# A change to a kernel

A Trainium2 kernel in Tile. Each change is traced through the code before it is run; then its result is given, and at the end why.

## The kernel

This version passes the check below. Parts that the changes do not touch are left out, as marked.

~~~python
from contextlib import ExitStack
import concourse.bass as bass
import concourse.tile as tile
from concourse import mybir
from concourse._compat import with_exitstack
from concourse.masks import make_identity
F32 = mybir.dt.float32
BF16 = mybir.dt.bfloat16
I32 = mybir.dt.int32
U16 = mybir.dt.uint16
AF = mybir.ActivationFunctionType
ALU = mybir.AluOpType
PSUM = bass.MemoryType.PSUM
DRAM = bass.MemoryType.DRAM
P = 128
EPS = 1e-5
GRP = 52
SUB = 4
RUNS = 4
RED = 8
@with_exitstack
def general_path(
# ... lines 23 to 39 left out
):
    nc = tc.nc
    N, D = x.shape
    H = w1aT.shape[1]
    E = src.shape[0]
    NT = E // P
    NB = N // P + 1
    assert E % P == 0 and N % P != 0 and 2 * D == P and H == P
    NS = -(-(NT + NB) // (RUNS * RED)) * RUNS * RED
    RUN = NS // RUNS
    NPAD = NS - NT
    W = D + 2
    const = ctx.enter_context(tc.tile_pool(name="const", bufs=1))
    dram = ctx.enter_context(tc.tile_pool(name="dram", bufs=1, space=DRAM))
    rows = dram.tile([P * NS, W], F32, name="rows")
    sums = dram.tile([P * NS, D + 1], F32, name="sums")
    by_edge = ctx.enter_context(ExitStack())
    ep = by_edge.enter_context(tc.tile_pool(name="edge", bufs=1))
    src_i = ep.tile([P, NT], I32, name="src_i")
    nc.sync.dma_start(src_i, src.rearrange("(p t) -> p t", p=P))
    dst_i = ep.tile([P, NT], I32, name="dst_i")
    nc.scalar.dma_start(dst_i, dst.rearrange("(p t) -> p t", p=P))
    ident = const.tile([P, P], F32, name="ident")
    make_identity(nc, ident)
    iota_i = const.tile([P, P], I32, name="iota_i")
    nc.gpsimd.iota(iota_i, pattern=[[1, P]], base=0, channel_multiplier=0)
    iota = const.tile([P, P], F32, name="iota")
    nc.vector.tensor_copy(iota, iota_i)
    diff_i = const.tile([P, P], I32, name="diff_i")
    nc.gpsimd.iota(diff_i, pattern=[[1, P]], base=0, channel_multiplier=-1)
    before = const.tile([P, P], F32, name="before")
    nc.vector.tensor_scalar(before, diff_i, 0.0, None, op0=ALU.is_gt)
    ones = const.tile([P, P], F32, name="ones")
    nc.vector.memset(ones, 1.0)
    part_i = const.tile([P, 1], I32, name="part_i")
    nc.gpsimd.iota(part_i, pattern=[[0, 1]], base=0, channel_multiplier=NS)
    q = ep.tile([P, NPAD], F32, name="q")
    nc.gpsimd.iota(q, pattern=[[P, NPAD]], base=0, channel_multiplier=1, allow_small_or_imprecise_dtypes=True)
    t_f = ep.tile([P, NS], F32, name="t_f")
    nc.gpsimd.iota(t_f, pattern=[[1, NS]], base=0, channel_multiplier=0, allow_small_or_imprecise_dtypes=True)
    padrow = const.tile([P, W], F32, name="padrow")
    nc.vector.memset(padrow, 0.0)
    nc.vector.memset(padrow[:, D + 1 : D + 2], -1.0)
    eps = const.tile([P, 1], F32, name="eps")
    nc.vector.memset(eps, EPS)
    def load(ap, name):
        t = const.tile(list(ap.shape), F32, name=name)
        nc.scalar.dma_start(t, ap)
        return t
    def column(ap, name):
        t = const.tile([ap.shape[0], 1], F32, name=name)
        nc.scalar.dma_start(t, ap.rearrange("(p o) -> p o", o=1))
        return t
    def row(ap, name):
        t = const.tile([P, ap.shape[0]], F32, name=name)
        nc.scalar.dma_start(t, bass.AP(tensor=ap.tensor, offset=ap.offset, ap=[[0, P], [1, ap.shape[0]]]))
        return t
# ... lines 97 to 102 left out
    ahead = 2
    assert NT % GRP == 0 and GRP % SUB == 0
    mp = by_edge.enter_context(tc.tile_pool(name="msg", bufs=ahead + 1))
    edge_v = edge.rearrange("(p t) f -> p t f", p=P)
    msgs = {}
    def loads(g):
        msg = mp.tile([P, GRP, 2 * D], F32, name="msg")
        msgs[g] = msg
        nc.sync.dma_start(msg[:, :, D:], edge_v[:, g * GRP : (g + 1) * GRP, :])
        for k in range(GRP):
            t = g * GRP + k
            nc.gpsimd.indirect_dma_start(
                out=msg[:, k, :D],
                out_offset=None,
                in_=x,
                in_offset=bass.IndirectOffsetOnAxis(ap=dst_i[:, t : t + 1], axis=0),
            )
    for g in range(min(ahead, ngrp)):
        loads(g)
    hi = ep.tile([P, NT], BF16, name="hi")
    aux = ep.tile([P, NT, 2], F32, name="aux")
    rowidx = ep.tile([P, NT], I32, name="rowidx")
    padidx = ep.tile([P, NPAD], I32, name="padidx")
    keep = const.tile([P, NS], F32, name="keep")
    lastidx = const.tile([P, NB], I32, name="lastidx")
    cross = const.tile([P, RUNS - 1, NB], F32, name="cross")
    running = [const.tile([P, NB], F32, name=f"running{i}") for i in range(2)]
    def to_rows(idx, slot_i, n, pool):
        a = pool.tile([P, n], I32, name="slot_lo")
        nc.vector.tensor_scalar(a, slot_i, P - 1, None, op0=ALU.bitwise_and)
        b = pool.tile([P, n], I32, name="slot_hi")
        nc.vector.tensor_scalar(b, slot_i, 7, None, op0=ALU.arith_shift_right)
        nc.vector.scalar_tensor_tensor(idx, a, float(NS), b, op0=ALU.mult, op1=ALU.add)
    with tc.tile_pool(name="sort", bufs=1) as sp, tc.tile_pool(name="sort_ps", bufs=1, space=PSUM) as spp:
        tmp_i = sp.tile([P, NT], I32, name="tmp_i")
        nc.vector.tensor_scalar(tmp_i, src_i, 7, None, op0=ALU.arith_shift_right)
        nc.vector.tensor_copy(hi, tmp_i)
        lo_i = sp.tile([P, NT], I32, name="lo_i")
        nc.vector.tensor_scalar(lo_i, src_i, P - 1, None, op0=ALU.bitwise_and)
        nc.vector.memset(aux[:, :, 0], 1.0)
        nc.scalar.copy(aux[:, :, 1], lo_i)
        cnt = sp.tile([P, NB], F32, name="cnt")
        mask0 = sp.tile([P, NT], BF16, name="mask0")
        for b in range(NB):
            nc.vector.tensor_scalar(
                mask0, hi, float(b), None, op0=ALU.is_equal, op1=ALU.add, accum_out=cnt[:, b : b + 1]
            )
        ps = spp.tile([P, 2, NB], F32, name="cnt_ps")
        nc.tensor.matmul(ps[:, 0, :], before, cnt, start=True, stop=True)
        nc.tensor.matmul(ps[:, 1, :], ones, cnt, start=True, stop=True)
        total = sp.tile([P, NB], F32, name="total")
        nc.vector.tensor_copy(total, ps[:, 1, :])
        tiles_i = sp.tile([P, NB], I32, name="tiles_i")
        nc.vector.tensor_scalar(tiles_i, total, 1.0, float(P - 1), op0=ALU.max, op1=ALU.add)
        tiles_s = sp.tile([P, NB], I32, name="tiles_s")
        nc.vector.tensor_scalar(tiles_s, tiles_i, 7, None, op0=ALU.arith_shift_right)
        tiles = sp.tile([P, NB], F32, name="tiles")
        nc.vector.tensor_copy(tiles, tiles_s)
        ends = sp.tile([P, NB], F32, name="ends")
        nc.vector.tensor_tensor_scan(ends, ones[:, :NB], tiles, 0.0, op0=ALU.mult, op1=ALU.add)
        starts = sp.tile([P, NB], F32, name="starts")
# ... lines 164 to 166 left out
        last = sp.tile([P, NB], F32, name="last")
        nc.vector.tensor_scalar(last, ends, -1.0, None, op0=ALU.add)
        part_f = sp.tile([P, 1], F32, name="part_f")
        nc.vector.tensor_copy(part_f, part_i)
        nc.vector.tensor_scalar(lastidx, last, part_f, None, op0=ALU.add)
        pads = sp.tile([P, NB], F32, name="pads")
        nc.vector.scalar_tensor_tensor(pads, tiles, float(P), total, op0=ALU.mult, op1=ALU.subtract)
        padend = sp.tile([P, NB], F32, name="padend")
        nc.vector.tensor_tensor_scan(padend, ones[:, :NB], pads, 0.0, op0=ALU.mult, op1=ALU.add)
        padstart = sp.tile([P, NB], F32, name="padstart")
        nc.vector.tensor_sub(padstart, padend, pads)
        pslot = sp.tile([P, NPAD], F32, name="pslot")
        nc.vector.tensor_copy(pslot, q)
        pedge = sp.tile([P, NPAD], F32, name="pedge")
# ... lines 181 to 185 left out
        pslot_i = sp.tile([P, NPAD], I32, name="pslot_i")
# ... lines 187 to 200 left out
    CH = min(8, ngrp)
    with (
        tc.tile_pool(name="slot", bufs=2) as slp,
        tc.tile_pool(name="slot1", bufs=1) as slp1,
        tc.tile_pool(name="orow", bufs=2) as op,
        tc.tile_pool(name="ew", bufs=3) as ew,
        tc.tile_pool(name="eps", bufs=2, space=PSUM) as eps_p,
    ):
        one16 = slp1.tile([P, CH * GRP], U16, name="one16")
        nc.vector.memset(one16, 1)
        state = {"i": 0}
        def slots(c0, c1):
# ... lines 213 to 215 left out
            slot = slp1.tile([P, n], F32, name="slot", padded_shape=[P, CH * GRP])
            for b in range(NB):
                mask = slp.tile([P, n], U16, name="mask", padded_shape=[P, CH * GRP])
                nc.vector.tensor_scalar(mask, hi[:, c0:c1], float(b), None, op0=ALU.is_equal)
                scan = slp.tile([P, n], F32, name="scan", padded_shape=[P, CH * GRP])
                nc.vector.tensor_tensor_scan(
# ... lines 222 to 229 left out
            slot_i = slp1.tile([P, n], I32, name="slot_i", padded_shape=[P, CH * GRP])
            nc.vector.tensor_copy(slot_i, slot)
            to_rows(rowidx[:, c0:c1], slot_i, n, slp1)
        def scatter(idx, data):
            s = nc.gpsimd.indirect_dma_start(
                out=rows,
                out_offset=bass.IndirectOffsetOnAxis(ap=idx, axis=0),
                in_=data,
                in_offset=None,
            )
            tc.declare_no_dep(s.ins, group="slots", reason="each slot is written once")
            tc.add_to_no_dep_group("slots", s.ins)
        def edges(g):
            msg = msgs.pop(g)
            orow = op.tile([P, GRP, W], F32, name="orow")
            nc.scalar.copy(orow[:, :, D:], aux[:, g * GRP : (g + 1) * GRP, :])
            for k0 in range(0, GRP, SUB):
                tr = eps_p.tile([P, SUB * P], F32, name="tr")
                for j in range(SUB):
                    nc.tensor.transpose(tr[:, j * P : (j + 1) * P], msg[:, k0 + j, :], ident)
                mT = ew.tile([P, SUB * P], F32, name="mT")
                nc.vector.tensor_copy(mT, tr)
                p1 = eps_p.tile([P, SUB * P], F32, name="p1")
                nc.tensor.matmul(p1, w1a_t, mT, start=True, stop=True)
                h1 = ew.tile([P, SUB * P], F32, name="h1")
                nc.scalar.activation(h1, p1, AF.Relu, bias=b1a_t)
                p2 = eps_p.tile([P, SUB, D], F32, name="p2")
# ... lines 257 to 272 left out
        for g in range(ngrp):
            if g in chunks and g != firsts[-1]:
                slots(*chunks[firsts[firsts.index(g) + 1]])
            if g + ahead < ngrp:
# ... lines 277 to 281 left out
    NF = N // P
    REM = N - NF * P
    np_ = ctx.enter_context(tc.tile_pool(name="node", bufs=1))
    zin = np_.tile([P, NB, 2 * D], F32, name="zin")
# ... lines 286 to 288 left out
    agg = np_.tile([P, NB, D + 1], F32, name="agg")
    ends_at = np_.tile([P, RUNS, D + 1], F32, name="ends_at")
    rows_v = rows.rearrange("(p r t) f -> p r t f", p=P, r=RUNS)
    sums_v = sums.rearrange("(p r t) f -> p r t f", p=P, r=RUNS)
    with (
        tc.tile_pool(name="rd", bufs=3) as rp,
        tc.tile_pool(name="rd_ps", bufs=6, space=PSUM) as rpp,
    ):
        was = None
        for t0 in range(0, RUN, RED):
            rt = rp.tile([P, RUNS, RED, W], F32, name="rt")
            nc.sync.dma_start(rt, rows_v[:, :, t0 : t0 + RED, :])
            oh = rp.tile([P, RUNS, RED, P], F32, name="oh")
# ... lines 302 to 307 left out
            acc = rp.tile([P, RUNS, RED, D + 1], F32, name="acc")
            for j in range(RED):
                ps = rpp.tile([P, RUNS, D + 1], F32, name="sum_ps")
# ... lines 311 to 324 left out
    with (
        tc.tile_pool(name="node1", bufs=1) as n1,
        tc.tile_pool(name="nw", bufs=3) as nw,
        tc.tile_pool(name="nw_ps", bufs=2, space=PSUM) as nps,
    ):
# ... lines 330 to 336 left out
        for r in range(RUNS - 1):
            part = n1.tile([P, NB, D + 1], F32, name="part")
# ... lines 339 to 345 left out
        xb = n1.tile([P, NB, D], F32, name="xb")
        nc.vector.tensor_add(xb, zin[:, :, :D], br_t[:, None, :].to_broadcast([P, NB, D]))
        rc = n1.tile([P, NB], F32, name="rc")
        y = n1.tile([P, NB, D], F32, name="y")
        mv = n1.tile([P, NB, 2], F32, name="mv")
        for b0 in range(0, NB, SUB):
            n = min(SUB, NB - b0)
            bs = slice(b0, b0 + n)
            nc.vector.tensor_scalar(rc[:, bs], agg[:, bs, D], 1.0, None, op0=ALU.max)
            nc.vector.reciprocal(rc[:, bs], rc[:, bs])
            nc.vector.tensor_tensor(
                zin[:, bs, D:], agg[:, bs, :D], rc[:, bs, None].to_broadcast([P, n, D]), op=ALU.mult
            )
            tr = nps.tile([P, SUB * P], F32, name="ntr")
            for j in range(n):
                nc.tensor.transpose(tr[:, j * P : (j + 1) * P], zin[:, b0 + j, :], ident)
            zT = nw.tile([P, SUB * P], F32, name="zT")
            nc.vector.tensor_copy(zT[:, : n * P], tr[:, : n * P])
            p1 = nps.tile([P, SUB * P], F32, name="np1")
            nc.tensor.matmul(p1[:, : n * P], w2a_t, zT[:, : n * P], start=True, stop=True)
            z1 = nw.tile([P, SUB * P], F32, name="z1")
            nc.scalar.activation(z1[:, : n * P], p1[:, : n * P], AF.Relu, bias=b2a_t)
            p2 = nps.tile([D, SUB * P], F32, name="np2")
            nc.tensor.matmul(p2[:, : n * P], w2b_t, z1[:, : n * P], start=True, stop=True)
            z2 = nw.tile([D, SUB * P], F32, name="z2")
            nc.scalar.activation(z2[:, : n * P], p2[:, : n * P], AF.Identity, bias=b2b_t)
            p3 = nps.tile([P, SUB, D], F32, name="np3")
            for j in range(n):
                js = slice(j * P, (j + 1) * P)
                nc.tensor.matmul(p3[:, j, :], z2[:, js], wrz_t, start=True, stop=False)
                nc.tensor.matmul(p3[:, j, :], zT[:D, js], wrx_t, start=False, stop=True)
            nc.vector.tensor_add(y[:, bs, :], p3[:, :n, :], xb[:, bs, :])
            st = nw.tile([P, SUB, 6], F32, name="st")
            for j in range(n):
                nc.vector.bn_stats(st[:, j, :], y[:, b0 + j, :])
                nc.vector.bn_aggr(mv[:, b0 + j, :], st[:, j, :])
        rstd = n1.tile([P, NB], F32, name="rstd")
        nc.scalar.activation(rstd, mv[:, :, 1], AF.Sqrt, bias=eps)
        nc.vector.reciprocal(rstd, rstd)
        for b in range(NB):
            nc.vector.tensor_scalar(
                y[:, b, :], y[:, b, :], mv[:, b, 0:1], rstd[:, b : b + 1], op0=ALU.subtract, op1=ALU.mult
            )
        nc.sync.dma_start(out[: NF * P].rearrange("(b p) f -> p b f", p=P), y[:, :NF, :])
        nc.sync.dma_start(out[NF * P :], y[:REM, NF, :])
NG = 13
WIN = 64
STEP = 77
EPOCHS = (82, 17, 14, 7, 4)
NEAR = 8
Y_AHEAD = 32
HEAD = 117
FULL = (4, 8, 12, 16, 18)
BIG = 2.0**20
LATE = 4
BUFS = 3
RD = 6
SUMS, TILES = 3, 14
SEG = 9
PRE = 6
ROWS, EDGES, READS = 5, 4, 9
SPREAD = 4.8
EARLY = 14
CLEAR = 4
LEAD = 2
FAR = -1000.0
def order_of(ngr):
    return [i * STEP % ngr for i in range(ngr)]
@with_exitstack
def fast_path(
    ctx: ExitStack,
    tc: tile.TileContext,
    flag: bass.AP,
    xT: bass.AP,
    srcT: bass.AP,
    dst: bass.AP,
    first: bass.AP,
    edgeT: bass.AP,
    w1b: bass.AP,
    w2b: bass.AP,
    w1aT: bass.AP,
    b1a: bass.AP,
    w1bT: bass.AP,
    b1b: bass.AP,
    w2aT: bass.AP,
    b2a: bass.AP,
    w2bT: bass.AP,
# ... lines 433 to 436 left out
):
    nc = tc.nc
    D, N = xT.shape
    H = w1aT.shape[1]
    NT = srcT.shape[1]
    E = NT * P
    NB = N // P + 1
    NGR = NT // NG
    REM = N - (NB - 1) * P
    NE = len(EPOCHS)
    W = H + 2
    BLK = NG
    HALF = -(-NB // 2)
    T = BLK + 1
    order = order_of(NGR)
    assert NT % NG == 0 and NGR == sum(EPOCHS) and HEAD % BLK == 0 and sorted(order) == list(range(NGR))
    class Epoch:
        pass
    class Step:
        def __init__(self, epoch, at, lo, hi):
            self.epoch, self.at, self.lo, self.hi = epoch, at, lo, hi
    def by_bin(of_bin, of_rest):
        return [of_bin] * (NB - 1) + [of_rest]
    def edges_of(b, n):
        nodes = min(N, (b + 1) * P) - b * P
        mean = n * BLK * P * nodes * (1 / N - 1 / E)
        return nodes, mean, SPREAD * mean**0.5
    def low_of(b, n):
        _, mean, dev = edges_of(b, n)
        return max(0, int(mean - dev)) // P
    epochs, at_blk = [], 0
    for e, n in enumerate(EPOCHS):
        ep_ = Epoch()
        ep_.first, ep_.end = at_blk, at_blk + n
        at_blk += n
        taken = order[ep_.first : ep_.end]
        def top_of(b):
            nodes, mean, dev = edges_of(b, n)
            own = [
                min((g + 1) * N / NGR, b * P + nodes) - max(g * N / NGR, b * P)
                for g in taken
            ]
            own = sum(v for v in own if v > 0)
            rest = E % N if b == NB - 1 and NGR - 1 in taken else 0
            return -(-int(mean + own + rest + dev + 2 * SPREAD) // P)
        ep_.cap = by_bin(max(top_of(b) for b in range(NB - 1)), top_of(NB - 1))
        ep_.low = by_bin(low_of(0, n), low_of(NB - 1, n))
        ep_.steps, lo = [], by_bin(0, 0)
        for t in FULL if e == 0 else ():
            at = next(k for k in range(n) if low_of(0, k) >= t)
            hi_ = by_bin(t, low_of(NB - 1, at))
            ep_.steps.append(Step(ep_, at, lo, hi_))
            lo = hi_
        assert all(a <= b for a, b in zip(lo, ep_.low))
        ep_.steps.append(Step(ep_, ep_.end, lo, ep_.cap))
        epochs.append(ep_)
    steps = [st for ep_ in epochs for st in ep_.steps]
    PADT = max(c - l for ep_ in epochs[:BUFS] for c, l in zip(ep_.cap, ep_.low))
    STRIDE = max(epochs[0].cap) * P
    for e, ep_ in enumerate(epochs[BUFS:]):
        assert all(a >= b for a, b in zip(epochs[e % BUFS].cap, ep_.cap))
    const = ctx.enter_context(tc.tile_pool(name="fconst", bufs=1))
    dram = ctx.enter_context(tc.tile_pool(name="fdram", bufs=1, space=DRAM))
    buffers = [dram.tile([NB * STRIDE, W], F32, name=f"rows{i}") for i in range(BUFS)]
    for e, ep_ in enumerate(epochs):
        ep_.rows = buffers[e % BUFS]
    relt = dram.tile([NGR, NG * P], BF16, name="relt")
    ytab = dram.tile([NB * P, H], F32, name="ytab")
    by_edge = ctx.enter_context(ExitStack())
    ep = by_edge.enter_context(tc.tile_pool(name="fedge", bufs=1))
    base_i = const.tile([1, NGR], I32, name="base_i")
    nc.sync.dma_start(base_i, first.rearrange("(o g) -> o g", o=1))
    rt_all = ep.tile([P, READS, RD * W], F32, name="rt")
    rts = [rt_all[:, i, :].rearrange("p (t f) -> p t f", f=W) for i in range(READS)]
    def lent(i, n):
        return rt_all.rearrange("p i f -> p (i f)")[:, i : i + n]
    src_i = lent(0, NT).bitcast(I32)
    nc.sync.dma_start(src_i[:, :HEAD], srcT[:, :HEAD])
    near_i = const.tile([P, NEAR], I32, name="near_i")
    nc.sync.dma_start(near_i[D:, :], first[:NEAR].rearrange("(o g) -> o g", o=1).to_broadcast([WIN, NEAR]))
    def load(ap, name):
        t = const.tile(list(ap.shape), F32, name=name)
        nc.sync.dma_start(t, ap)
        return t
    def column(ap, name):
        t = const.tile([ap.shape[0], 1], F32, name=name)
        nc.sync.dma_start(t, ap.rearrange("(p o) -> p o", o=1))
        return t
    w1x_t = const.tile([D + 1, H], F32, name="w1x_t")
    nc.scalar.dma_start(w1x_t[:D, :], w1aT[:D])
    nc.scalar.dma_start(w1x_t[D:, :], b1a.rearrange("(o p) -> o p", o=1))
    MV = 4
    mvs = const.tile([P, MV, H], F32, name="mv")
    nc.scalar.dma_start(mvs[:D], w1aT[D:, None, :].to_broadcast([D, MV, H]))
    mv = [mvs[:, i, :] for i in range(MV)]
    zT = const.tile([P, NB * P], F32, name="zT")
    near = lent(2 * NT + NG * P * 3 // 2, NEAR * WIN).rearrange("p (g w) -> p g w", w=WIN)
    nc.vector.memset(zT[:D, N:], 0.0)
    iota_i = const.tile([P, P], I32, name="iota_i")
    nc.gpsimd.iota(iota_i, pattern=[[1, P]], base=0, channel_multiplier=0)
    diff_i = const.tile([P, P], I32, name="diff_i")
    nc.gpsimd.iota(diff_i, pattern=[[1, P]], base=0, channel_multiplier=-1)
    eye_b = const.tile([P, P], F32, name="eye_b")
    nc.vector.tensor_scalar(eye_b, diff_i, 0.0, BIG, op0=ALU.is_equal, op1=ALU.mult)
    ones = const.tile([P, P], F32, name="ones")
    nc.vector.memset(ones, 1.0)
    part_i = const.tile([P, 1], I32, name="part_i")
    nc.gpsimd.iota(part_i, pattern=[[0, 1]], base=0, channel_multiplier=1)
    part_f = const.tile([P, 1], F32, name="part_f")
    nc.vector.tensor_copy(part_f, part_i)
    nc.gpsimd.memset(near[: D + 1], 1.0)
    for e, ep_ in enumerate(epochs):
        ep_.tot = const.tile([P, 2 * HALF], F32, name=f"tot{e}")
    win_i = const.tile([1, NGR], I32, name="win_i")
    nc.vector.tensor_scalar(win_i, base_i, float(N - WIN), None, op0=ALU.min)
    hi = ep.tile([P, NT], BF16, name="hi")
    lo = ep.tile([P, NT], BF16, name="lo")
    rowidx = ep.tile([P, NT], I32, name="rowidx")
    def bins(c0, c1):
        tmp_i = lent(NT, NT)[:, c0:c1].bitcast(I32)
        nc.vector.tensor_scalar(tmp_i, src_i[:, c0:c1], 7, None, op0=ALU.arith_shift_right)
        nc.vector.tensor_copy(hi[:, c0:c1], tmp_i)
        nc.vector.tensor_scalar(tmp_i, src_i[:, c0:c1], P - 1, None, op0=ALU.bitwise_and)
        nc.scalar.copy(lo[:, c0:c1], tmp_i)
    ident = const.tile([P, P], F32, name="ident")
    make_identity(nc, ident)
    padrow = const.tile([P, PADT * W], F32, name="padrow")
    nc.gpsimd.memset(padrow, 0.0)
    eps = const.tile([P, 1], F32, name="eps")
    nc.gpsimd.memset(eps, EPS)
    part = const.tile([P, NB, H + 1], F32, name="part")
    with (
        tc.tile_pool(name="orow", bufs=1) as op,
        tc.tile_pool(name="oh", bufs=3) as ohp,
        tc.tile_pool(name="node", bufs=4) as nodep,
        tc.tile_pool(name="cps", bufs=1, space=PSUM) as cpp,
        tc.tile_pool(name="slotp", bufs=1, space=PSUM) as slpp,
        tc.tile_pool(name="sps", bufs=2, space=PSUM) as spp,
        tc.tile_pool(name="hps", bufs=3, space=PSUM) as hp,
    ):
        by_slot = ctx.enter_context(ExitStack())
        rp = by_slot.enter_context(tc.tile_pool(name="rhs", bufs=1))
        slp = by_slot.enter_context(tc.tile_pool(name="slot", bufs=2))
        slp1 = by_slot.enter_context(tc.tile_pool(name="slot1", bufs=1))
        orows = [op.tile([P, BLK, W], F32, name=f"orow{i}") for i in range(ROWS)]
        for r in orows:
            nc.gpsimd.memset(r[:, :, H], 1.0)
        rhss = [rp.tile([P, NG * P], F32, name=f"rhs{i}") for i in range(EDGES)]
        def edges(g):
            nc.sync.dma_start(rhss[g % EDGES][:D, :], edgeT[:, g * NG * P : (g + 1) * NG * P])
        dst_i = lent(2 * NT, NG * P)[:NGR].bitcast(I32)
        rel = lent(2 * NT + NG * P, NG * P // 2)[:NGR].bitcast(BF16)
        out_of = const.tile([P, 2], F32, name="out_of")
        nc.vector.memset(out_of, 0.0)
        at_i = const.tile([NGR, 1], I32, name="at_i")
        at_f = const.tile([NGR, 1], F32, name="at_f")
        def load_x():
            half = NB // 2 * P
            nc.sync.dma_start(
                zT[D : D + 1, :].rearrange("o (b p) -> o b p", p=P), ones[:1, None, :].to_broadcast([1, NB, P])
            )
            nc.sync.dma_start(zT[:D, :half], xT[:, :half])
            nc.sync.dma_start(zT[:D, half:N], xT[:, half:])
        def load_dst():
            nc.sync.dma_start(at_i, first.rearrange("(g o) -> g o", o=1))
            nc.sync.dma_start(dst_i, dst.rearrange("(g e) -> g e", e=NG * P))
        def places_in_windows():
            nc.vector.tensor_scalar(at_f, at_i, float(N - WIN), None, op0=ALU.min)
            nc.vector.tensor_scalar(rel, dst_i, at_f, None, op0=ALU.subtract)
            nc.sync.dma_start(relt, rel)
        yv = ytab.rearrange("(b p) h -> p b h", p=P)
        def y_rows(b_lo, b_hi):
            for b0 in range(b_lo, b_hi, SUB):
                n = min(SUB, b_hi - b0)
                ps = hp.tile([P, SUB, H], F32, name="h_ps")
# ... lines 612 to 620 left out
        steady = cpp.tile([P, 512], F32, name="ramp")
# ... lines 622 to 628 left out
        on = words.bitcast(BF16)
        one_w = const.tile([P, P], BF16, name="one_w")
        nc.vector.memset(one_w, 1.0)
        before_w = const.tile([P, P], BF16, name="before_w")
# ... lines 633 to 641 left out
        none_b = const.tile([P, 2 * HALF], BF16, name="none_b")
        nc.vector.memset(none_b, 0.0)
        NBAD = 5 + 5 * NE + 2 * len(FULL)
        bad = const.tile([P, NBAD], F32, name="bad")
        nc.vector.memset(bad, 0.0)
        early = const.tile([P, 2 * HALF], F32, name="early")
        places = {}
        def place(lo, hi_):
            if (lo, hi_) not in places:
                places[lo, hi_] = const.tile([P, hi_ - lo], F32, name=f"place{lo}_{hi_}")
                for t0, n in tiles_of(lo, hi_):
                    at = slp.tile([P, 1], F32, name="at")
                    nc.vector.tensor_scalar(at, part_f, float(n), float(t0 * P), op0=ALU.mult, op1=ALU.add)
                    nc.vector.tensor_scalar(
                        places[lo, hi_][:, t0 - lo : t0 - lo + n], ramp[:, :n], at, None, op0=ALU.add
                    )
            return places[lo, hi_]
        def unused(ep_):
            st = ep_.steps[-1]
            for i, (b0, b1) in enumerate(((0, NB - 1), (NB - 1, NB))):
                n, c = b1 - b0, st.hi[b0] - st.lo[b0]
                m = const.tile([P, n * c], BF16, name=f"unused{epochs.index(ep_)}_{i}")
                nc.vector.tensor_tensor(
                    m.rearrange("p (b t) -> p b t", t=c),
                    place(st.lo[b0], st.hi[b0])[:, None, :].to_broadcast([P, n, c]),
                    ep_.tot[:, b0:b1, None].to_broadcast([P, n, c]),
                    op=ALU.is_ge,
                )
                ep_.unused = getattr(ep_, "unused", ()) + (m,)
        def wrong(tot, tiles, sign, pool):
            for b0, b1 in ((0, NB - 1), (NB - 1, NB)):
                if tiles[b0] > 0:
                    over = pool.tile([P, NB], F32, name="over")
                    nc.vector.tensor_scalar(
                        over[:, b0:b1], tot[:, b0:b1], float(tiles[b0] * P), None, op0=sign, op1=ALU.add,
                        accum_out=bad[:, state["bad"] :][:, :1],
                    )
                    state["bad"] += 1
        def tiles_of(lo, hi_):
            t0 = lo
            while t0 < hi_:
                n = -(-(hi_ - t0) // -(-(hi_ - t0) // RD))
                yield t0, n
                t0 += n
        hads = {}
        def bins_of(k):
            ep_ = epoch_of[k]
            c0 = k * BLK
            oh = slp.tile([P, 2 * HALF * T], BF16, name="bins")
            had = slp.tile([P, 2 * HALF * T], BF16, name="had")
            by_bin = oh.rearrange("p (b t) -> p b t", t=T)
            was = none_b if k == ep_.first else state["had"][:, :, BLK]
            nc.vector.tensor_tensor(by_bin[:, :, 0], was, on.rearrange("p (b t) -> p b t", t=T)[:, :, 1], op=ALU.mult)
            nc.vector.tensor_tensor(
                by_bin[:, :, 1:],
                ramp[:, : 2 * HALF, None].to_broadcast([P, 2 * HALF, BLK]),
                hi[:, None, c0 : c0 + BLK].to_broadcast([P, 2 * HALF, BLK]),
                op=ALU.is_equal,
            )
# ... lines 701 to 704 left out
        def counts_of(oh, had):
            ps = slpp.tile([P, 2, 512], F32, name="cnt_ps")
            for i in range(2):
                v = ps[:, i, : HALF * T].rearrange("p (b t) -> p b t", t=T)
                b = slice(i * HALF, (i + 1) * HALF)
                nc.tensor.matmul(v, one_w, had[:, b, :], start=True, stop=False)
                nc.tensor.matmul(v[:, :, :BLK], before_w, oh[:, b, 1:], start=False, stop=True)
            return ps
        def slots(k, ps):
            ep_ = epoch_of[k]
            c0 = k * BLK
            at = (k - ep_.first) % SEG * BLK
            if at == 0:
                m = min(ep_.end - k, SEG) * BLK
                state["bin"] = slp1.tile([P, SEG * BLK], F32, name="bin_at")[:, :m]
                nc.vector.tensor_scalar(
                    state["bin"], hi[:, c0 : c0 + m], float(STRIDE), -BIG, op0=ALU.mult, op1=ALU.add
                )
            v = ps[:, :, : HALF * T].rearrange("p i (b t) -> p i b t", t=T)
            row = slp.tile([P, T], F32, name="row")
            nc.vector.tensor_reduce(row, v.rearrange("p i b t -> p t i b"), axis=mybir.AxisListType.XY, op=ALU.max)
            def by_now(t):
                nc.vector.tensor_copy(t.rearrange("p (i b) -> p i b", i=2), v[:, :, :, BLK])
            s = nc.vector.scalar_tensor_tensor(
                rowidx[:, c0 : c0 + BLK], row[:, :BLK], BIG + STRIDE - 1,
                state["bin"][:, at : at + BLK], op0=ALU.min, op1=ALU.add,
            )
            state["slots"] = s.ins
# ... lines 733 to 735 left out
            for st in ep_.steps[:-1]:
                if k + 1 == st.at:
                    full = slp1.tile([P, 2 * HALF], F32, name="full")
                    by_now(full)
                    wrong(full, st.hi, ALU.is_lt, slp)
            if k + 1 == ep_.end:
                by_now(ep_.tot)
                unused(ep_)
                if (ep_.end - ep_.first) * BLK > 255:
                    most = slp.tile([P, 2 * HALF], F32, name="most")
                    nc.vector.tensor_scalar(
                        most, hads[k][:, :, BLK], 255.5, None, op0=ALU.is_gt, op1=ALU.add,
                        accum_out=bad[:, state["bad"] :][:, :1],
                    )
                    state["bad"] += 1
        def group(g):
            rhs = rhss[g % EDGES]
            if g < NEAR:
                all_of = dst[g * NG * P : (g + 1) * NG * P].rearrange("(o e) -> o e", o=1)
                s = nc.sync.dma_start(rhs[D:, :].bitcast(I32), all_of.to_broadcast([WIN, NG * P]))
                edges(g)
                with tc.issue_after(s.ins):
                    w = nc.sync.value_load(win_i[0:1, g : g + 1], min_val=0, max_val=N - WIN)
                nc.sync.dma_start(near[:D, g, :], xT[:, bass.ds(w, WIN)])
# ... lines 760 to 765 left out
            )
            with tc.issue_after(s.ins):
                w = nc.sync.value_load(win_i[0:1, g : g + 1], min_val=0, max_val=N - WIN)
            m = mv[g % MV]
            nc.sync.dma_start(m[D:, :], ytab[bass.ds(w, WIN), :])
            return rhs, rel, m
        def columns(g):
            rhs, rel, _ = made[g]
            if g < NEAR:
                nc.vector.tensor_tensor(
                    rhs[D:, :], rhs[D:, :].bitcast(I32), near_f[D:, g : g + 1].to_broadcast([WIN, NG * P]),
                    op=ALU.is_equal,
                )
                return
            nc.vector.tensor_tensor(
                rhs[D:, :].rearrange("p (h e) -> p h e", h=2), rel,
                in_win[D:, :, None].to_broadcast([WIN, 2, NG * P // 2]), op=ALU.is_equal,
            )
        def window(g):
            ps = hp.tile([P, H], F32, name="h_ps")
            nc.tensor.matmul(ps[D:, :], near[: D + 1, g, :], w1x_t, start=True, stop=True)
            nc.scalar.copy(mv[g % MV][D:, :], ps[D:, :])
        made = {}
        done = {}
        def hidden(k, parts):
            orow = orows[k % ROWS]
            rhs, _, m = made[k]
            for k0, n in parts:
                ps = hp.tile([P, SUB, H], F32, name="h_ps")
                for j in range(n):
                    c = k0 + j
                    done[k, c] = nc.tensor.matmul(
                        ps[:, j, :], rhs[:, c * P : (c + 1) * P], m, start=True, stop=True
                    ).ins.name
                nc.scalar.activation(orow[:, k0 : k0 + n, :H], ps[:, :n, :], AF.Relu)
        def scatter(k):
            ep_ = epoch_of[k]
            e, orow = epochs.index(ep_), orows[k % ROWS]
            for j in range(BLK):
                t = k * BLK + j
                s = nc.gpsimd.indirect_dma_start(
                    out=ep_.rows,
# ... lines 808 to 814 left out
                scattered[t] = s.ins.name
                later = (k + LEAD, {0: 9, 7: BLK - 1}.get(j))
                if later in done:
                    tc.add_manual_dep(
                        s.ins, done[later],
                        mybir.DependencyInfo(mybir.DependencyClass.Sync, mybir.DependencyReason.DATA),
                        reason="first-layer rows are kept ahead of the scatters",
                    )
                for i, st in enumerate(ep_.steps[:-1]):
                    if st.at <= k:
                        tc.declare_no_dep(s.ins, group=f"reads{i}", reason="later edges have later slots")
                if k < EARLY:
                    tc.declare_no_dep(s.ins, group="cleared", reason="no edge has these slots yet")
                if k == EARLY and j == 0:
                    for c in cleared:
                        tc.add_manual_dep(
                            s.ins, c.name,
                            mybir.DependencyInfo(mybir.DependencyClass.Sync, mybir.DependencyReason.DATA),
                            reason="edges may have these slots",
                        )
        cleared, scattered = [], {}
        def clear(e, i):
            ep_ = epochs[e]
            v = ep_.rows.rearrange("(b s) f -> b s f", b=NB)
            step = (NB - 1) // CLEAR
            parts = [(i * step, (i + 1) * step)] + [(NB - 1, NB)] * (i == CLEAR - 1)
            for b0, b1 in parts:
                c, l = ep_.cap[b0], ep_.low[b0]
                if c == l:
                    continue
                s = nc.scalar.dma_start(
                    v[b0:b1, l * P : c * P, :].rearrange("b (p r) f -> p b (r f)", p=P),
                    padrow[:, None, : (c - l) * W].to_broadcast([P, b1 - b0, (c - l) * W]),
                )
                if e == 0:
                    tc.declare_no_dep(s.ins, group="slots0", reason="no edge has these slots yet")
                    tc.add_to_no_dep_group("cleared", s.ins)
                    cleared.append(s.ins)
        def read(k, st, b0, nb, t0, n):
            rt = rts[state["rt"] % READS][:, : nb * n, :]
            state["rt"] += 1
            v = st.epoch.rows.rearrange("(b s) f -> b s f", b=NB)[b0 : b0 + nb, t0 * P : (t0 + n) * P, :]
            s = nc.sync.dma_start(
                rt.rearrange("p (b t) f -> p b (t f)", b=nb), v.rearrange("b (p t) f -> p b (t f)", p=P)
            )
            if st is not st.epoch.steps[-1]:
                for j in range(st.at, k + 1):
                    tc.declare_no_dep(s.ins, group=f"block{j}", reason="later edges have later slots")
                tc.add_to_no_dep_group(f"reads{st.epoch.steps.index(st)}", s.ins)
            for t in range((st.at - 1) * BLK, st.at * BLK):
                tc.add_manual_dep(
                    s.ins, scattered[t],
                    mybir.DependencyInfo(mybir.DependencyClass.Sync, mybir.DependencyReason.DATA),
                    reason="edges that may have these slots",
                )
            return rt
        def nodes_of(st, reads):
            ep_ = st.epoch
            res, at_tile = ohp.tile([P, TILES, P], F32, name="oh"), 0
            for b0, nb, t0, n, rt in reads:
                node = rt[:, :, H + 1]
                if st is ep_.steps[-1] and t0 + n > ep_.low[b0]:
                    rest = int(b0 == NB - 1)
                    at = (0 if rest else b0 * (st.hi[b0] - st.lo[b0])) + t0 - st.lo[b0]
                    node = nodep.tile([P, RD], F32, name="node")[:, : nb * n]
                    nc.vector.scalar_tensor_tensor(
                        node, ep_.unused[rest][:, at : at + nb * n], FAR, rt[:, :, H + 1], op0=ALU.mult, op1=ALU.add
                    )
                nc.vector.tensor_tensor(
                    res[:, at_tile : at_tile + nb * n, :],
                    ramp[:, None, :].to_broadcast([P, nb * n, P]),
                    node[:, :, None].to_broadcast([P, nb * n, P]),
                    op=ALU.is_equal,
                )
                at_tile += nb * n
            return res
        def summed(st, reads, oh, of_bin):
            at_tile = 0
            for b0, nb, t0, n, rt in reads:
                for j in range(nb):
                    b = b0 + j
                    for t in range(n):
                        nc.tensor.matmul(
                            of_bin(b), oh[:, at_tile, :], rt[:, j * n + t, : H + 1],
                            start=t0 + t == st.lo[b], stop=t0 + t == st.hi[b] - 1,
                        )
                        at_tile += 1
        def reads_of(st):
            res, b = [], 0
            while b < NB:
                lo, hi_ = st.lo[b], st.hi[b]
                nb, c = 1, hi_ - lo
                while b + nb < NB and (st.lo[b + nb], st.hi[b + nb]) == (lo, hi_) and (nb + 1) * c <= RD:
                    nb += 1
                res += [(b, nb, t0, n) for t0, n in tiles_of(lo, hi_)]
                b += nb
            return res
        def groups_of(st):
            res, bins_, tiles = [], 0, 0
            for b, nb, t0, n in reads_of(st):
                c = nb * (st.hi[b] - st.lo[b])
                if t0 == st.lo[b]:
                    if not res or bins_ + nb > SUMS or tiles + c > TILES:
                        res.append([])
                        bins_, tiles = 0, 0
                    bins_, tiles = bins_ + nb, tiles + c
                res[-1].append((b, nb, t0, n))
            return res
        class Sums:
            def __init__(self, k, st, reads):
                self.st, self.reads = st, [(*r, read(k, st, *r)) for r in reads]
                self.b0 = reads[0][0]
                self.nb = reads[-1][0] + reads[-1][1] - self.b0
        issued, marked, totals = [], [], []
        def mark():
            if issued:
                g = issued.pop(0)
                g.oh = nodes_of(g.st, g.reads)
                marked.append(g)
        def collect(n):
            while len(totals) > n:
                g = totals.pop(0)
                to = part[:, g.b0 : g.b0 + g.nb, :]
                if g.st is steps[0]:
                    nc.scalar.copy(to, g.ps[:, : g.nb, :])
                else:
                    nc.vector.tensor_add(to, to, g.ps[:, : g.nb, :])
        def sum_next():
            if not marked:
                mark()
            g = marked.pop(0)
            g.ps = spp.tile([P, SUMS, H + 1], F32, name="sum_ps")
            summed(g.st, g.reads, g.oh, lambda b: g.ps[:, b - g.b0, :])
            totals.append(g)
            mark()
            collect(1)
            return g
        epoch_of = [ep_ for ep_ in epochs for _ in range(ep_.end - ep_.first)]
        groups_at = [[] for _ in range(NGR + LATE)]
        for st, after in zip(steps, steps[1:]):
            grs = groups_of(st)
            n = after.at - st.at
            for i in range(n):
                groups_at[st.at + LATE + i] = [(st, g) for g in grs[i * len(grs) // n : (i + 1) * len(grs) // n]]
        to_issue = []
        def issue(k):
            while to_issue and sum(len(g.reads) for g in issued + marked) + len(to_issue[0][1]) <= READS:
                issued.append(Sums(k, *to_issue.pop(0)))
        clears = {5 + 2 * i: (0, i) for i in range(CLEAR)}
        for e in range(1, BUFS):
            clears.update({8 * e + 2 + 2 * i: (e, i) for i in range(CLEAR)})
        assert max(clears) < EPOCHS[0] and 5 + 2 * CLEAR <= EARLY
        nq = zT
        xr = const.tile([P, NB, D], F32, name="xr")
        def nodes_ahead(b0):
            n = min(SUB, NB - b0)
            cols = slice(b0 * P, (b0 + n) * P)
            qp = hp.tile([P, SUB * P], F32, name="h_ps")
            nc.tensor.matmul(qp[:, : n * P], w2x_t, zT[: D + 1, cols], start=True, stop=True)
            xp = hp.tile([P, 2, SUB, D], F32, name="h_ps")
# ... lines 975 to 997 left out
        for k, ep_ in enumerate(epoch_of):
# ... lines 999 to 1001 left out
            to_issue += groups_at[k]
            nc.scalar.copy(orows[k % ROWS][:, :, H + 1], lo[:, k * BLK : (k + 1) * BLK])
            if k == 0:
                hidden(k, ((0, 4), (4, 3), (7, 3), (10, 3)))
# ... lines 1006 to 1022 left out
            if k == NEAR - 2:
                bins(HEAD, NT)
                for i, o in enumerate((ALU.min, ALU.max)):
                    nc.vector.tensor_reduce(out_of[:NGR, i : i + 1], rel, axis=mybir.AxisListType.X, op=o)
            if k == 1:
                wn1b, wn2b = load(w1b, "wn1b"), load(w2b, "wn2b")
                b1b_c, b2b_c = column(b1b, "b1b_c"), column(b2b, "b2b_c")
                w2x_t = const.tile([D + 1, H], F32, name="w2x_t")
# ... lines 1031 to 1034 left out
                wrx_t = const.tile([D + 1, D], F32, name="wrx_t")
                nc.sync.dma_start(wrx_t[:D, :], wrT[D:])
                nc.sync.dma_start(wrx_t[D:, :], br.rearrange("(o p) -> o p", o=1))
            if k == 4:
                wps = hp.tile([P, P], F32, name="h_ps")
                nc.tensor.matmul(wps, wn1b, w2m_t, start=True, stop=True)
                wam_t = const.tile([P, P], F32, name="wam_t")
                nc.vector.tensor_copy(wam_t, wps)
                wps = hp.tile([P, D], F32, name="h_ps")
                nc.tensor.matmul(wps, wn2b, wrz_t, start=True, stop=True)
                wzz_t = const.tile([P, D], F32, name="wzz_t")
                nc.vector.tensor_copy(wzz_t, wps)
                nwzz_t = const.tile([P, D], F32, name="nwzz_t")
                nc.vector.tensor_scalar(nwzz_t, wps, -1.0, None, op0=ALU.mult)
                wps = hp.tile([P, H + D], F32, name="h_ps")
# ... lines 1050 to 1057 left out
                clear(*clears[k])
            issue(k)
            for i in range(max(due, 1)):
                if due > 0:
                    sum_next()
                    issue(k)
                if i == 0 and k + 1 < NGR:
                    slots(k + 1, counts)
                if i == min(1, max(due, 1) - 1):
                    if k > 0:
                        hidden(k, ((10, 3),))
                    made.pop(k)
                    if k >= LEAD:
                        scatter(k - LEAD)
            if due == 0:
                collect(0)
            if k == NEAR - 5:
                y_rows(0, Y_AHEAD)
            if k == NEAR - 4:
                y_rows(Y_AHEAD, NB)
                places_in_windows()
        for k in range(NGR - LEAD, NGR):
            scatter(k)
        for k in range(NGR, NGR + LATE):
            to_issue += groups_at[k]
            issue(k)
            while issued or marked:
                sum_next()
                issue(k)
        last = steps[-1]
        NF = N // P
        by_slot.close()
        with tc.tile_pool(name="nw", bufs=3) as nw:
            class Nodes:
                def __init__(self, g):
                    self.b0, self.nb = g.b0, g.nb
                    self.bins = slice(g.b0, g.b0 + g.nb)
                    self.cols = slice(g.b0 * P, (g.b0 + g.nb) * P)
                def means(self):
                    rc = nw.tile([P, SUMS], F32, name="rc")[:, : self.nb]
                    nc.vector.tensor_scalar(rc, part[:, self.bins, H], 1.0, None, op0=ALU.max)
                    nc.vector.reciprocal(rc, rc)
                    self.agg = nw.tile([P, SUMS, H], F32, name="agg")
                    for j in range(self.nb):
                        nc.scalar.activation(
                            self.agg[:, j, :], part[:, self.b0 + j, :H], AF.Copy, scale=rc[:, j : j + 1]
                        )
                def turned(self):
                    tr = hp.tile([P, SUMS * P], F32, name="h_ps")
                    for j in range(self.nb):
                        nc.tensor.transpose(tr[:, j * P : (j + 1) * P], self.agg[:, j, :], ident)
                    self.aT = nw.tile([P, SUMS * P], F32, name="aT")[:, : self.nb * P]
                    nc.scalar.copy(self.aT, tr[:, : self.nb * P])
                def layer(self):
                    p1 = hp.tile([P, SUMS * P], F32, name="h_ps")[:, : self.nb * P]
                    nc.tensor.matmul(p1, wam_t, self.aT, start=True, stop=True)
                    nc.vector.tensor_max(nq[:, self.cols], nq[:, self.cols], p1)
                def residual(self):
                    p3 = hp.tile([P, SUMS, D], F32, name="h_ps")
                    for j in range(self.nb):
                        b = slice((self.b0 + j) * P, (self.b0 + j + 1) * P)
                        nc.tensor.matmul(p3[:, j, :], nq[:, b], wzz_t, start=True, stop=True)
                    y = self.y = nw.tile([P, SUMS, D], F32, name="y")
                    nc.vector.tensor_add(y[:, : self.nb, :], p3[:, : self.nb, :], xr[:, self.bins, :])
                    st = nw.tile([P, SUMS, 6], F32, name="st")
                    self.mvr = nw.tile([P, SUMS, 2], F32, name="mvr")
                    for j in range(self.nb):
                        nc.vector.bn_stats(st[:, j, :], y[:, j, :])
                    for j in range(self.nb):
                        nc.vector.bn_aggr(self.mvr[:, j, :], st[:, j, :])
                def written(self):
                    n, y, mvr, b0 = self.nb, self.y, self.mvr, self.b0
                    rstd = nw.tile([P, SUMS], F32, name="rstd")
                    nc.scalar.activation(rstd[:, :n], mvr[:, :n, 1], AF.Sqrt, bias=eps)
                    nc.vector.reciprocal(rstd[:, :n], rstd[:, :n])
                    off = nw.tile([P, SUMS], F32, name="off")
                    nc.vector.scalar_tensor_tensor(
                        off[:, :n], mvr[:, :n, 0], -1.0, rstd[:, :n], op0=ALU.mult, op1=ALU.mult
                    )
                    for j in range(n):
                        nc.scalar.activation(
                            y[:, j, :], y[:, j, :], AF.Identity, bias=off[:, j : j + 1], scale=rstd[:, j : j + 1]
                        )
                    full = min(n, NF - b0)
                    if full > 0:
                        nc.sync.dma_start(
                            out[b0 * P : (b0 + full) * P].rearrange("(b p) f -> p b f", p=P), y[:, :full, :]
                        )
                    if full < n:
                        nc.sync.dma_start(out[NF * P :], y[:REM, full, :])
            to_issue += [(last, g) for g in groups_of(last)]
            n_last, on_way = len(to_issue), []
            for i in range(n_last + 5):
                issue(NGR)
                if i < n_last:
# ... lines 1153 to 1162 left out
            for ep_ in epochs:
                wrong(ep_.tot, ep_.cap, ALU.is_gt, nw)
                wrong(ep_.tot, ep_.low, ALU.is_lt, nw)
            past = nw.tile([P, 1], F32, name="past")
            nc.vector.tensor_scalar(past, part_f, float(REM), None, op0=ALU.is_ge)
            cnt_all = nw.tile([P, NB], F32, name="cnt_all")
            nc.vector.tensor_copy(cnt_all, part[:, :, H])
            nc.vector.tensor_add(cnt_all[:, NB - 1 :], cnt_all[:, NB - 1 :], past)
            none = nw.tile([P, NB], F32, name="none")
# ... lines 1172 to 1175 left out
            bad_ps = slpp.tile([P, NBAD], F32, name="cnt_ps")
            nc.tensor.matmul(bad_ps, ones, bad, start=True, stop=True)
            sum_bad = nw.tile([P, 1], F32, name="sum_bad")
# ... lines 1179 to 1181 left out
_WEIGHTS = ["W1a", "b1a", "W1b", "b1b", "W2a", "b2a", "W2b", "b2b", "Wr", "br"]
def kernel(**inputs):
    import numpy as np
    import concourse.bacc as bacc
    from concourse.bass_utils import run_bass_kernel_spmd
    x, src, dst, edge = (np.asarray(inputs[k]) for k in ("x", "src", "dst", "edge_attr_64"))
# ... lines 1188 to 1192 left out
    of = (np.asarray(order_of(src.size // (P * NG)))[:, None] * (P * NG) + np.arange(P * NG)).reshape(-1)
    src_o, dst_o, edge_o = src[of], dst[of], edge[of]
    arrays = {
# ... lines 1196 to 1201 left out
        "dst_o": dst_o,
        "first": dst_o[:: P * NG],
        "edgeT": edge_o.T,
    }
# ... lines 1206 to 1211 left out
    ap = {
        k: nc.dram_tensor(k, a.shape, mybir.dt.from_np(a.dtype), kind="ExternalInput").ap()
# ... lines 1214 to 1216 left out
    out = nc.dram_tensor("out_dram", x.shape, F32, kind="ExternalOutput").ap()
    weights = [ap[k] for k in _WEIGHTS]
    with tile.TileContext(nc) as tc:
        with tc.tile_pool(name="flag", bufs=1) as fp:
            flag = fp.tile([P, 1], I32, name="flag")
            fast_path(
                tc, flag, *[ap[k] for k in ("xT", "srcT", "dst_o", "first", "edgeT", "w1b", "w2b")], *weights, out
            )
            odd = nc.values_load(flag[0:1, 0:1], min_val=0, max_val=1000000)
            with tc.If(odd > 0):
                general_path(tc, *[ap[k] for k in ("x", "src", "dst", "edge")], *weights, out)
    return run_bass_kernel_spmd(nc, [arrays], core_ids=[0]).results[0]["out_dram"]
~~~

## The check

Each version is built for the chip and then run in the instruction-level simulator with its race detector on. The run must end, and the outputs must be finite and agree with the reference within bounds. A version can fail by a data race, a semaphore race, a deadlock, NaN or inf, wrong values, a read of memory that it has not written, or a refusal by the build. The simulator fills memory that was never written with NaN and refuses most reads of bytes that still belong to an earlier tile. Tile gives a tile its slot at its first write; tiles of one tag take their slots in the order in which the code first writes them, while other ready work may be reordered; a deadlock over slots is found when the kernel is built.

## Change 1, to the kernel above

~~~diff
--- before.py
+++ after.py
@@ -391,13 +391,13 @@
 NG = 13
 WIN = 64
 STEP = 77
-EPOCHS = (82, 17, 14, 7, 4)
+EPOCHS = (82, 17, 13, 7, 4, 1)
 NEAR = 8
 Y_AHEAD = 32
 HEAD = 117
 FULL = (4, 8, 12, 16, 18)
 BIG = 2.0**20
-LATE = 4
+LATE = 3
 BUFS = 3
 RD = 6
 SUMS, TILES = 3, 14
@@ -904,7 +904,7 @@
             while b < NB:
                 lo, hi_ = st.lo[b], st.hi[b]
                 nb, c = 1, hi_ - lo
-                while b + nb < NB and (st.lo[b + nb], st.hi[b + nb]) == (lo, hi_) and (nb + 1) * c <= RD:
+                while b + nb < NB and (st.lo[b + nb], st.hi[b + nb]) == (lo, hi_) and (nb + 1) * c <= RD and nb < SUMS:
                     nb += 1
                 res += [(b, nb, t0, n) for t0, n in tiles_of(lo, hi_)]
                 b += nb
@@ -1087,7 +1087,7 @@
         last = steps[-1]
         NF = N // P
         by_slot.close()
-        with tc.tile_pool(name="nw", bufs=3) as nw:
+        with tc.tile_pool(name="nw", bufs=3) as nw, tc.tile_pool(name="ny", bufs=8) as ny:
             class Nodes:
                 def __init__(self, g):
                     self.b0, self.nb = g.b0, g.nb
@@ -1117,7 +1117,7 @@
                     for j in range(self.nb):
                         b = slice((self.b0 + j) * P, (self.b0 + j + 1) * P)
                         nc.tensor.matmul(p3[:, j, :], nq[:, b], wzz_t, start=True, stop=True)
-                    y = self.y = nw.tile([P, SUMS, D], F32, name="y")
+                    y = self.y = ny.tile([P, SUMS, D], F32, name="y")
                     nc.vector.tensor_add(y[:, : self.nb, :], p3[:, : self.nb, :], xr[:, self.bins, :])
                     st = nw.tile([P, SUMS, 6], F32, name="st")
                     self.mvr = nw.tile([P, SUMS, 2], F32, name="mvr")
~~~

### Trace

1. The diff, hunk by hunk.
   - `EPOCHS` becomes (82, 17, 13, 7, 4, 1): six epochs, so there is one more `tot`, one more `unused` pair, more `bad` columns and a new user of `buffers[2]`.
   - `LATE` 4 to 3: the index into `groups_at`, and the iteration at which reads are issued.
   - `reads_of`: bins per read capped by `nb < SUMS`.
   - A new pool `ny`, bufs=8.
   - `y` moves from `nw` to `ny`.

2. Sizes. 82+17+13+7+4+1 = 124, the old sum, so `NGR == sum(EPOCHS)` holds; NT = 1612 and E = 206336. N is not printed. N = 6250 (33·6250 = 206250, padded to a multiple of 128) suits the formulas and is used as a working value: NB = 49, REM = 106, HALF = 25, HALF·T = 350 ≤ 512.

3. Caps and lows by `edges_of` (33.05 edges per block for a full bin, about 50 own edges).
   - n=17: low 3, cap 6.
   - n=13: mean 429.6, dev 99.5, low 2, cap 589/128 → 5. The rest bin has low 2, cap 4. The old n=14 gives the same four numbers.
   - n=7: low 1, cap 3 (rest low 0, cap 3).
   - n=4: low 0, cap 2.
   - n=1: 33+50.4+27.6+9.6 = 120.6 → cap 1; rest 62 → 1.
   
   The assert on `epochs[BUFS:]` compares 24≥3, 6≥2, 5≥1 and holds. `PADT` is about 5, as before.

4. Does epoch 5 read unwritten DRAM? It uses `buffers[5 % 3]`, epoch 2's buffer, tile 0 of each bin. Epoch 2 fills at least 2 tiles per bin by `low`, and `clear` pads low to cap. Tile 0 holds finite old rows. Those past the count get `FAR` from `ep_.unused`, since `t0 + n > ep_.low[b0]` is 1 > 0. A count outside the bounds is flagged by `wrong`. Closed.

5. Index range of `groups_at`, length 127. Epoch 2 (at 112, n=7) lands at 115..121; epoch 3 (at 119, n=4) at 122..125; epoch 4 (at 123, n=1) at 126. The last index fits, and `range(NGR, NGR + LATE)` visits 124, 125 and 126.

6. LATE=3 against `scattered[t]`: a read at iteration st.at+3 needs `scatter(st.at-1)`, emitted at iteration st.at+1 through `scatter(k - LEAD)`. The keys exist. For a partial step the later blocks are exempted by `range(st.at, k + 1)`, and the manual Sync edges cover the last block before it. Could the earlier read on the sync queue wait in a circle? That scatter waits on `done[(k+2, 9 or 12)]`, matmuls of block st.at+1 emitted by iteration st.at+1. All edges point backward in the code, so there is no cycle.

7. Is epoch 2's data overwritten before it is read? Only `scatter(123)` writes `buffers[2]` for epoch 5, and it is emitted after the main loop. The printed exemptions of a scatter concern its own epoch's steps and `k < EARLY`; neither covers this pair, so reads emitted earlier are ordered by Tile. Epoch 2 has 24 groups (5-tile bins in pairs, the last with the rest bin: 14 tiles), the last queued at 121. Iterations 121, 122 and 123 call `issue` with room for 9 reads, about 4 groups at a time. `due` is in left-out lines, so how quickly they drain is not visible; three iterations of slack remain. This stays as residual risk.

   Epoch 1's reads are queued by 114; epoch 4's first scatter is emitted at 121.

8. `nb < SUMS`: with c=1 the old test would let nb reach 6 against `sum_ps` of 3 bins. Now nb stops at 3. 48 bins divide by 3, so no read mixes bin 48 with the others, and `unused[0]` (48 columns) is never overrun: the last slice is 45..48. c=2 gives nb=3 and c=3 gives nb=2, as before. `sum_ps` is 3·129·4 = 1548 B, inside one 2 KiB bank.

9. `bad`: the added epoch uses at most 2+2+1 columns, and `NBAD` grows by 5 with `NE`. `bin_at` for epoch 5 has m = 13 columns; `was` is `none_b` at its first block. `bins_of` and `slots` are partly left out.

10. Pools. `y` is 768 B; 8 instead of 3 slots add 3840 B, after `by_slot.close()` freed `rhs` alone at 4·6656 = 26624 B; `nw` needs well under 20 KiB. The permanent growth is a few hundred bytes of const tiles; left-out tiles prevent a total. Each `y` is written by `tensor_add` before `bn_stats`, and `written` uses `self.y`. More slots only lengthen its permitted life. The final epoch has 17 groups, the same count as the old cap-2 epoch.

11. Weighing: no certain fault. The riskiest new access is epoch 5's scatter into `buffers[2]`, closed by its place after the loop, behind reads queued by 121, with draining by the unseen `due` the remaining doubt. Wrong values would be the likeliest failure. The forecast is a pass.

Verdict before the run: it passes the check (chance of passing: 80 in 100).

### Result

The version failed with a data race.

~~~text
RaceCondition: Single-core race (core 0)
READ(rows1_65) without proper synchronization with prior op WRITE(rows1_65) that updates DMASW7_49 to 3200, but this READ only waited on DMASW7_49 >= 3184. Both are SDMA packets (numbered per (queue, engine) ring, over the whole run, in the order their producers registered them): prior is packet #1599 on SWDGE queue 0 (qPoolDynamic) engine 14; current is packets on HWDGE queue of SP (qSPDynamicHW) engines 0,1,2,3,4,5,6,7,8,9,10,11,12,13,14,15 (#825 on engine 0): different DMA queues, and nothing but a waited semaphore orders packets across queues. Remedy: wait the earlier DMA's semaphore befor [cut]
Prior Instruction I-14820 :  PL DMACopy wait:S[PE_49]>=4035 out=[dt.float32@rows1_65_set:[[130, 156800], [1, 130]]] in=[dt.float32@orow1_150_set:[[1690, 128], [1, 130]], dt.int32@rowidx_108_set+1573:[[1612, 128], [1, 1]], R[Pool_last_index_14818]] queue=qPoolDynamic mode=Copy oob_is_err=True cce_op=AluOpType.bypass single_packet=False ant_dge_precooked=False  update:S[DMASW7_49]+=16
Current Instruction I-15215 :  SP DMACopy wait:S[PE_49]>=4140 out=[dt.float32@rt_74_set+780:[[7020, 128], [260, 3], [1, 260]]] in=[dt.float32@rows1_65_set:[[260, 128], [416000, 3], [1, 260]]] queue=qSPDynamicHW mode=Copy oob_is_err=True cce_op=AluOpType.bypass single_packet=False ant_dge_precooked=True  update:S[DMAHW7_49]+=16
~~~

## Trying a fix

The prior line is a scatter from `orow1` with `rowidx` column 1573 = 121·13: block 121, `j` 0. The current line reads three bins of two tiles from `rows1`, so epoch 4, blocks 119 to 122. `read` adds manual edges only to block `st.at - 1`, here 122. That scatter waits through `later` for `done[123, 9]`; block 122 has no such wait, since block 124 does not exist, so it can be issued first. The read's wait for 3184 then misses the increment to 3200. The left-out no-dependency declarations likely remove the automatic edge. `EPOCHS` ending in `4, 1` set this off: the old epoch 4 ended with block 123, whose last columns follow `done[123, 9]`. A repair has to make a read wait for the delayed blocks too; doing it in `read` serves every epoch and partial step. The message's remedy is cut.

~~~diff
--- before.py
+++ after.py
@@ -862,5 +862,5 @@
                     tc.declare_no_dep(s.ins, group=f"block{j}", reason="later edges have later slots")
                 tc.add_to_no_dep_group(f"reads{st.epoch.steps.index(st)}", s.ins)
-            for t in range((st.at - 1) * BLK, st.at * BLK):
+            for t in range(max(st.epoch.first, st.at - 1 - LEAD) * BLK, st.at * BLK):
                 tc.add_manual_dep(
                     s.ins, scattered[t],
~~~

Epoch 4's reads now wait for blocks 120, 121 and 122, so the scatter at 1573 is counted wherever the scheduler puts it. Block 119's gates lie at block 121, before its last columns are ready. All added edges go back to scatters already emitted, with keys in `scattered`, so no cycle arises. The new risks are up to 39 edges a read, shifted ordering, and a second race at epoch 5's reuse of `buffers[2]`. A pass is likelier than not. Chance of passing: 77 in 100.

The patched version passed the check.

The run confirms that edges to `scattered` for blocks 120 to 122 clear the reported race, and shows no second one at `buffers[2]`; it was not run on a chip. The patch cures the fault with a real wait. Other epochs' reads gain the same edges without a test of their need, so some may be more order than needed. The automatic edge's removal remains a guess at left-out lines.

## Why change 1 failed

Ready scatters may be reordered, so waits on one block's scatters cover an earlier block only as far as it was issued before them. The Trainium skill's DMA page says that only a completion semaphore orders DMAs, so a chip could read stale rows too. Before the change the final epoch ended at block 123, so its reads waited on 123's scatters, likely issued late enough.

The trace in hindsight. Step 6 went wrong: "the manual Sync edges cover the last block before it" was taken as enough. It assumed that scatters are issued in block order. The step stated that `scatter(st.at-1)` waits on `done[(k+2, 9 or 12)]`; in fact only `j` 0 and 7 of a block do, and in the last two blocks none does. It tested for a cycle, not for coverage.

Step 7 relied on "reads emitted earlier are ordered by Tile" for the reuse of `buffers[2]`, and never asked which scatters the epoch 4 reads wait for. Step 11 followed it and put the main risk at `buffers[2]`; the race was in `rows1`, on epoch 4's own rows, and the patched version passed with the reuse of `buffers[2]` unchanged.

Step 3 has two wrong numbers: the message's bin stride is 416000 / 130 = 3200 rows, or 25 tiles, so epoch 0's cap is 25 and not 24, and with low 19 at N = 6250 `PADT` is 6 and not about 5. The assert still holds, and this played no part in the race. The arithmetic of steps 5 and 8 recounts correctly.

To carry over. When a change moves epoch ends in a kernel whose reads wait by hand on only the last block's scatters, check whether earlier gated scatters can be issued after that block, above all at the tail, where the gates run out.
